# A change to a kernel

A Trainium2 kernel in raw Bass. Each change is traced through the code before it is run; then its result is given, and at the end why.

## The inputs

The reference program's inputs, by name, type and shape:

~~~text
L0_attn_x: float32 [8, 512, 128]
L0_attn_Wq: float32 [128, 128]
L0_attn_bq: float32 [128]
L0_attn_Wk: float32 [128, 128]
L0_attn_bk: float32 [128]
L0_attn_Wv: float32 [128, 128]
L0_attn_bv: float32 [128]
L0_attn_Wo: float32 [128, 128]
L0_attn_bo: float32 [128]
L0_ffn_W1: float32 [8, 128, 512]
L0_ffn_b1: float32 [8, 512]
L0_ffn_W2: float32 [8, 512, 128]
L0_ffn_b2: float32 [8, 128]
L0_ffn_Wr: float32 [128, 8]
L0_ffn_br: float32 [8]
L1_attn_Wq: float32 [128, 128]
L1_attn_Wk: float32 [128, 128]
L1_attn_Wv: float32 [128, 128]
L1_attn_Wo: float32 [128, 128]
L1_ffn_router_w: float32 [16, 128]
L1_ffn_router_b: float32 [16]
L1_ffn_w1: float32 [16, 128, 512]
L1_ffn_b1: float32 [16, 512]
L1_ffn_w2: float32 [16, 512, 128]
L1_ffn_b2: float32 [16, 128]
~~~

## The kernel

This version passes the check below. Parts that the changes do not touch are left out, as marked.

~~~python
from contextlib import ExitStack
import concourse.bass as bass
import numpy as np
from concourse import mybir
ALU = mybir.AluOpType
ACT = mybir.ActivationFunctionType
F32 = mybir.dt.float32
BF16 = mybir.dt.bfloat16
I32 = mybir.dt.int32
U32 = mybir.dt.uint32
AX_X = mybir.AxisListType.X
P = 128
D = 128
BATCHES, SEQ = 8, 512
TOKENS = BATCHES * SEQ
NT = TOKENS // P
GT = SEQ // P
NG = NT // GT
HEADS = 16
HD = D // HEADS
DFF = 512
FC = DFF // P
LN_EPS = 1e-5
CAPACITY = -(-5 * TOKENS * 2 // (4 * 16))
E0, S0 = 8, 2
E1, S1 = 16, CAPACITY // P
# ... lines 27 to 30 left out
REGION = TOKENS + S0 * P
SPARE = MOE[0]["tiles"] * S0 * P - PAIRS
ROW = D + 1
TAG = 65536.0
NEG = -3.0e38
WROW = FC * P + FC * D + FC + D
FFN0, ATTN, FFN1, LINATTN = range(4)
SUBLAYERS = [FFN0, ATTN, FFN0, FFN1, LINATTN, FFN1]
# ... lines 39 to 48 left out
V_RING = 3
# ... lines 50 to 53 left out
PAIR = 2
def constant_layout():
    at, out = 0, {}
    for name, n in [("ident", P), ("before", P), ("ones", P), ("tokid", NT), ("eoff", E1),
                    ("region", E1), ("jtab", 16), ("tile", MOE[0]["tiles"]),
# ... lines 59 to 95 left out
    at, out = 0, {}
# ... lines 97 to 100 left out
def build(nc, x_in, cst_in, w_in, ex0_in, ex1_in, out):
# ... lines 102 to 105 left out
    with ctx:
        def sb(name, shape, dt=F32):
            return ctx.enter_context(nc.sbuf_tensor(name, shape, dt))
        def sem(name):
            return ctx.enter_context(nc.semaphore(name))
        X = sb("X", [P, NT, D])
        CST = sb("CST", [P, CN])
        WT = sb("WT", [P, WN])
        BST = sb("BST", [P, NT, 6])
        LN = sb("LN", [P, 12, NT])
        MEAN, RSTD = LN[:, 0, :], LN[:, 1, :]
        YC = sb("YC", [P, 2, 2, GT, D])
        GATE = sb("GATE", [P, 2, NT])
        XS = sb("XS", [P, 2, GT, D])
        XT = sb("XT", [P, 2, SEQ])
        PS = ctx.enter_context(nc.psum_tensor("PS", [P, 8 * 512], F32))
        def bank(n, a=0, b=512):
            return PS[:, 512 * n + a:512 * n + b]
        def cst(name):
            a, n = CL[name]
            return CST[:, a:a + n]
        def wt(name):
            a, n = WL[name]
            return WT[:, a:a + n]
        ident = cst("ident")
# ... lines 131 to 149 left out
        cv = Carver()
        LG = cv([GT, E1])
        RT = [cv([GT, E1]) for _ in range(3)]
        OH = cv([2, GT, E1])
        PL = cv([2, GT, E1])
        MB = cv([2, GT, E1], BF16)
        SUM = cv([2, E1], BF16)
        SUMF = cv([E1])
        R1 = cv([20, NT])
        SLOT = cv([2, NT], U32)
# ... lines 160 to 168 left out
        XRB = cv([2, 2, GT, ROW])
        RKB = cv([2, GT * E0])
        shared = cv.at
        XR = cv([2, NT, ROW])
        WE = cv([RING, WROW])
        XP = cv([RING, S1, ROW])
        XPT = cv([PAIR, S1 * P])
        HT = cv([PAIR, FC, S1 * P])
# ... lines 177 to 182 stand in the diff
        KS = cv([QK_RING, 4, SEQ], BF16)
        QH = cv([HI_RING, 2, SEQ], BF16)
        KH = cv([HI_RING, 2, SEQ], BF16)
        PT = cv([2, 4, GT, SEQ])
        VA = cv([V_RING * GT, HEADS, HD + 1])
# ... lines 188 to 191 left out
        OT = cv([SEQ])
        RD = cv([GT, 4])
        AO = cv([GT, D])
        AT = cv([SEQ])
        QF = cv([2, SEQ])
        QT = cv([2, SEQ])
# ... lines 198 to 203 stand in the diff
        LKM = cv([2, GT, D])
        LKE = cv([2, GT, D])
        LKF = cv([2, GT, D])
        LV = cv([2, GT, D + 1])
        BD = cv([2, D + HEADS])
        LRD = cv([2, GT, HEADS])
        LDN = cv([2, GT, HEADS])
        LAO = cv([2, GT, D])
        LAT = cv([2, SEQ])
        ZERO = sb("ZERO", [P, S0, ROW])
        ones_bf = sb("ones_bf", [P, P], BF16)
        before_bf = sb("before_bf", [P, P], BF16)
        BUFS = [nc.dram_tensor("dispatched0", (E0 * REGION + SPARE, ROW), F32).ap(),
                nc.dram_tensor("dispatched1", (E1 * REGION, ROW), F32).ap()]
# ... lines 218 to 222 left out
        s_dve, s_pool_chain = sem("dve_step"), sem("pool_step")
        s_var, s_sd = sem("variance_ready"), sem("deviation_ready")
        s_xs, s_tr, s_xt = sem("xs_ready"), sem("xs_transposed"), sem("xt_ready")
        s_row = sem("rows_copied")
        s_batch = [sem(f"batch_dispatched{u}") for u in range(2)]
        s_stats, s_rk = sem("batch_stats_ready"), sem("ranks_copied")
        s_lg, s_lgc = sem("logits_done"), sem("logits_copied")
        s_gap, s_ex = sem("score_gap_ready"), sem("gap_exp_ready")
        s_sum = sem("choices_summed")
        s_mask, s_rank = sem("chosen_ready"), sem("ranks_done")
        s_counts, s_tiles, s_tails = sem("counts_done"), sem("tiles_ready"), sem("tails_cleared")
        s_slot, s_disp = sem("slots_ready"), sem("rows_dispatched")
# ... lines 235 to 240 left out
        s_yin = [sem(f"y_gathered{u}") for u in range(2)]
        s_comb = sem("group_combined")
        s_out = sem("out_stored")
        s_proj, s_rope, s_rot = sem("projected"), sem("rope_read"), sem("qk_roped")
        s_hi, s_r1, s_mid, s_lo = sem("hi_part"), sem("rest1"), sem("mid_part"), sem("lo_part")
# ... lines 246 to 261 left out
        s_ap, s_at, s_op, s_od = sem("ao_transposed"), sem("at_copied"), sem("wo_done"), sem("residual_done")
        s_lq, s_lqe, s_lqf = sem("lin_q_done"), sem("lin_q_exp"), sem("lin_q_ready")
        s_lk, s_lke, s_lkf = sem("lin_kv_done"), sem("lin_k_exp"), sem("lin_k_ready")
# ... lines 265 to 270 stand in the diff
        FFNS = [k for k in SUBLAYERS if k in (FFN0, FFN1)]
        def moe_of(f):
            return MOE[0 if FFNS[f] == FFN0 else 1]
        def first_kind(f):
            return sum(k == FFN0 for k in FFNS[:f])
# ... lines 276 to 284 left out
        def hidden_chunk(S, q):
            n = chunks_held(S)
            at = 2048 // n * (q % n)
# ... lines 288 to 297 stand in the diff
            return 0 <= n < NG
        class Chain:
            def __init__(self, eng, s):
                self.eng, self.s, self.n = eng, s, 0
            def __call__(self, ins):
                ins.then_inc(self.s, 1)
                self.n += 1
                self.eng.wait_ge(self.s, self.n)
            def many(self, *all_ins):
                for ins in all_ins:
                    ins.then_inc(self.s, 1)
                self.n += len(all_ins)
                self.eng.wait_ge(self.s, self.n)
        @block.sync
        def _(sp):
# ... lines 313 to 333 left out
            def fetches(L):
                for i in range(1, NG // 2):
                    fetch(L, i, 0)
                    fetch(L, i, 1)
            def moe(L):
# ... lines 339 to 342 left out
                S, tiles, ex = m["S"], m["tiles"], ex_in[SUBLAYERS[L] == FFN1]
                buf = BUFS[0 if S == S0 else 1]
                if S == S0:
                    sp.wait_ge(s_tiles, first_kind(f) + 1)
                    for e in range(E0):
                        end = sp.value_load(CNT[0:1, e:e + 1], min_val=e * REGION, max_val=e * REGION + TOKENS)
# ... lines 349 to 359 stand in the diff
                def load(i, c):
                    tau, r = i * RING + c, c % RING
                    if S == S0:
                        row = sp.value_load(TS[0:1, bass.ds(tau, 1)], min_val=0, max_val=E0 * REGION + SPARE - S0 * P)
                        e = sp.value_load(ET[0:1, bass.ds(tau, 1)], min_val=0, max_val=E0 - 1)
                    else:
                        row, e = tau * REGION, tau
                    if not (isinstance(i, int) and i == 0 and c < RING):
                        sp.wait_ge(s_yc, T0 + tau - (RING - 1))
# ... lines 369 to 380 left out
                for r in range(RING):
                    sp.wait_ge(s_yo[r], scattered0(f + 1, r))
                fetch(L, 0, 0)
# ... lines 384 to 389 stand in the diff
                                 QP[:, :, 0, :]).then_inc(s_qd, 16)
                def store_keys(b, n):
                    sp.dma_start(QKD[b, 1, PARTS * n:PARTS * n + PARTS].rearrange("a r t -> r a t"),
                                 QP[:, n, 1, :].unsqueeze(1).to_broadcast((P, PARTS, SEQ))).then_inc(s_qd, 16)
                def store(b):
                    sp.wait_ge(s_lo, b)
# ... lines 396 to 398 left out
                def store_first():
                    sp.wait_ge(s_lo0, 1)
# ... lines 401 to 425 left out
                for G in range(-EARLY, GROUPS):
                    b, g = G // 4, G % 4
                    if 0 <= G + 3 < GROUPS:
                        if g == 1:
                            sp.wait_ge(s_qd, STORES * (b + 2))
# ... lines 431 to 437 left out
                    elif g == 0 and batch(b + 1):
                        store(b + 1)
            for L, kind in enumerate(SUBLAYERS):
                if kind in (FFN0, FFN1):
# ... lines 442 to 447 stand in the diff
                t0 = i * (2 * GT) + u * GT
                sp.wait_ge(s_comb, i * 2 + (NG * ffn_of(L) + u + 1))
                sp.dma_start(res[:, bass.ds(t0, GT), :], X[:, bass.ds(t0, GT), :]).then_inc(s_out, 16)
# ... lines 451 to 456 left out
            sp.wait_ge(s_out, 16 * NG)
        @block.gpsimd
        def _(pool):
            nc.gpsimd.memset(ZERO[:, :, :], 0.0).then_inc(s_zero, 1)
            chain = Chain(pool, s_pool_chain)
            def moe(L):
                f = ffn_of(L)
                m, T0 = moe_of(f), TILES0[ffn_of(L)]
                S, tiles = m["S"], m["tiles"]
# ... lines 466 to 480 left out
                def scatter(i, c):
# ... lines 482 to 484 left out
                    for s in range(S):
                        pool.indirect_dma_start(YK, bass.IndirectOffsetOnAxis(ap=ID[:, r, s:s + 1], axis=0),
                                                YS[:, r, s, :], None).then_inc(s_yo[r], 16)
                whole = tiles // RING
                for i in range(0, whole):
                    for c in range(RING):
# ... lines 491 to 496 stand in the diff
                    pool.wait_ge(s_st1, b + 1)
                    deviation(cols).then_inc(s_rs1, 1)
                def rotate(b):
# ... lines 500 to 503 left out
                    pool.wait_ge(s_mid, b)
# ... lines 505 to 518 left out
            def deviation(cols):
# ... lines 520 to 543 left out
                    pool.tensor_scalar(rows[:, k, :, D], cst("tokid")[:, cols], TAG * (f + 1) + k * TOKENS, None,
                                       ALU.add).then_inc(s_pool_chain, 1)
# ... lines 546 to 552 left out
            def route_send(L, r):
# ... lines 554 to 563 left out
                more = pool.tensor_tensor(SUM[:, 1 - u, 0:E], SUM[:, u, 0:E], SUMF[:, 0:E], ALU.add)
# ... lines 565 to 569 left out
                chain(pool.tensor_tensor(w, w, cst("region")[:, 0:E].unsqueeze(1).to_broadcast((P, GT, E)), ALU.add))
# ... lines 571 to 576 left out
                pool.tensor_copy(SLOT[:, :, cols], R1[:, 9:11, cols]).then_inc(s_slot, 1)
                pool.wait_ge(s_slot, n)
                pool.wait_ge(s_row, n)
                for j in range(GT):
                    for k in range(2):
                        pool.indirect_dma_start(BUFS[0], bass.IndirectOffsetOnAxis(ap=SLOT[:, k, t0 + j:t0 + j + 1], axis=0),
                                                rows[:, k, j, :], None).then_inc(s_batch[u], 16)
            for L, kind in enumerate(SUBLAYERS):
                if kind in (FFN0, FFN1):
# ... lines 586 to 591 stand in the diff
                if i is None and not fused(L) and not hidden_route(L):
                    act.wait_ge(s_var, dev0(L) + 1)
                    act.activation(LN[:, 7, :], LN[:, 6, :], ACT.Sqrt).then_inc(s_sd, 1)
                elif i is not None and fused(L):
                    act.wait_ge(s_var, i * 2 + (dev0(L) + u + 1))
                    cols = bass.ds(i * (2 * GT) + u * GT, GT)
                    act.activation(LN[:, 7, cols], LN[:, 6, cols], ACT.Sqrt).then_inc(s_sd, 1)
            def transposed_group(L, i, u):
                act.wait_ge(s_tr, i * 2 + (rows0(L) + u + 1))
                act.activation(XT[:, u, :], bank(u), ACT.Copy).then_inc(s_xt, 1)
            def moe(L):
                f = ffn_of(L)
                m, T0 = moe_of(f), TILES0[ffn_of(L)]
                S, tiles = m["S"], m["tiles"]
# ... lines 606 to 609 left out
                def rows(i, u, more=True):
# ... lines 611 to 640 left out
            def attention(L):
                def front_rows(b):
                    act.wait_ge(s_tr, rows0(L) + b + 1)
                    act.activation(XT[:, 0, :], bank(7), ACT.Copy).then_inc(s_xt, 1)
# ... lines 645 to 660 left out
                def batch_rows(r):
                    act.wait_ge(s_tr2, r + 1)
                    act.activation(XT[:, 1, :], bank(7), ACT.Copy).then_inc(s_xt2, 1)
                def ranks(r):
                    act.wait_ge(s_rank, NG * ffn_of(L + 1) + r + 1)
                    act.activation(RKB[:, r % 2, :], bank(7, 0, GT * E0), ACT.Copy).then_inc(s_rk, 1)
# ... lines 667 to 682 left out
                def out_rows(b):
                    act.wait_ge(s_ap, b + 1)
                    act.activation(AT[:, :], bank(7), ACT.Copy).then_inc(s_at, 1)
                def step(G, j):
# ... lines 687 to 709 left out
                    if j == 1 and g == 0 and batch(b + 1) and b + 1 > 0:
                        middle_part(b + 1)
                first_parts()
                for G in range(4 - EARLY, GROUPS + LATE):
# ... lines 714 to 753 stand in the diff
                elif kind == ATTN:
                    attention(L)
                else:
                    linear(L)
        @block.tensor
        def _(pe):
            pe.wait_ge(s_cst, 16)
            pe.wait_ge(s_wt, 16)
            def transpose_group(L, i, u):
                pe.wait_ge(s_xs, i * 2 + (rows0(L) + u + 1))
                for j in range(GT):
                    mm = pe.transpose(bank(u, P * j, P * j + P), XS[:, u, j, :], ident)
                mm.then_inc(s_tr, 1)
            def moe(L):
                f = ffn_of(L)
                m, T0 = moe_of(f), TILES0[ffn_of(L)]
                E, S, tiles = m["E"], m["S"], m["tiles"]
                wr = wt("r0" if SUBLAYERS[L] == FFN0 else "r1")
                N = S * P
                def logits(i, u):
                    pe.wait_ge(s_xt, i * 2 + (rows0(L) + u + 1))
                    if not (isinstance(i, int) and i == 0):
                        pe.wait_ge(s_lgc, i * 2 + (NG * f + u - 1))
                    for j in range(GT):
                        mm = pe.matmul(bank(2 + u, E * j, E * j + E), XT[:, u, P * j:P * j + P], wr,
                                       start=True, stop=True)
                    mm.then_inc(s_lg, 1)
# ... lines 781 to 847 left out
                def steps(i):
                    for c in range(1, RING + 1):
                        turn(i, c + 1)
                        hidden(i, c)
                        outputs(i, c - 1)
# ... lines 853 to 861 left out
            def attention(L):
                def turn_front(b):
                    pe.wait_ge(s_xs, rows0(L) + b + 1)
                    for a in range(GT):
                        mm = pe.transpose(bank(7, P * a, P * a + P), XS[:, b % 2, a, :], ident)
                    mm.then_inc(s_tr, 1)
# ... lines 868 to 916 left out
                def turn_out(b):
                    pe.wait_ge(s_td, 4 * b + 4)
                    for a in range(GT):
                        mm = pe.transpose(bank(7, P * a, P * a + P), AO[:, a, :], ident)
                    mm.then_inc(s_ap, 1)
                def project(b):
                    pe.wait_ge(s_at, b + 1)
                    for a in range(GT):
                        mm = pe.matmul(bank(7, P * a, P * a + P), AT[:, P * a:P * a + P], wt("wo"),
                                       start=True, stop=True)
                    mm.then_inc(s_op, 1)
                fr = ffn_of(L + 1)
                def turn_rows(r):
                    pe.wait_ge(s_xs2, r + 1)
                    for a in range(GT):
                        mm = pe.transpose(bank(7, P * a, P * a + P), XRB[:, r % 2, 0, a, 0:D], ident)
                    mm.then_inc(s_tr2, 1)
# ... lines 934 to 1016 left out
                pe.wait_ge(s_xt, rows0(L) + 1)
                for n in range(4):
                    pe.matmul(bank(n), wt(("wq", "wqr", "wk", "wkr")[n]), XT[:, 0, :], start=True, stop=True)\
                      .then_inc(s_proj, 1)
                read = (s_xt, rows0(L) + 1)
                for G in range(4 - EARLY, GROUPS + LATE):
# ... lines 1023 to 1100 stand in the diff
                elif kind == ATTN:
                    attention(L)
                else:
                    linear(L)
        @block.vector
        def _(dve):
            chain = Chain(dve, s_dve)
            def group_stats(t0):
                for j in range(GT):
                    ins = dve.bn_stats(BST[:, bass.ds(t0 + j, 1), :].rearrange("p a b -> p (a b)"),
                                       X[:, bass.ds(t0 + j, 1), :].rearrange("p a b -> p (a b)"))
                return ins
# ... lines 1113 to 1157 left out
            def scale(L, i, u, steps):
                if fused(L):
                    scaling(L, bass.ds(i * (2 * GT) + GT * u, GT), i * 2 + u, steps)
            def front_steps(L):
                return (7 if L == 0 else 8) + 5 if fused(L) else 0
            def normalise(L, i, u, *waits):
                for s, n in waits:
                    dve.wait_ge(s, n)
                for j in range(GT):
                    t = i * (2 * GT) + (GT * u + j)
                    ins = dve.tensor_scalar(XS[:, u, j, :], X[:, bass.ds(t, 1), :].rearrange("p a b -> p (a b)"),
                                            MEAN[:, bass.ds(t, 1)], RSTD[:, bass.ds(t, 1)],
                                            ALU.subtract, ALU.mult)
                ins.then_inc(s_xs, 1)
# ... lines 1172 to 1174 left out
                E, S, tiles = m["E"], m["S"], m["tiles"]
# ... lines 1176 to 1179 left out
                        dve.tensor_scalar(XR[:, k, :, D], cst("tokid"), tag + k * TOKENS, None, ALU.add)\
# ... lines 1181 to 1196 left out
                    def best(k, scores):
                        m_, i_ = r[k][:, bass.ds(t0, GT)], r[2 + k][:, bass.ds(t0, GT)]
                        steps(dve.tensor_reduce(m_, scores, AX_X, ALU.max))
                        steps(dve.tensor_tensor(w[0], scores, m_.unsqueeze(2).to_broadcast((P, GT, E)), ALU.is_equal))
                        steps(dve.tensor_tensor(w[1], w[0], every("eoff"), ALU.mult))
                        steps(dve.tensor_reduce(i_, w[1], AX_X, ALU.min))
                        steps(dve.tensor_tensor(oh[k], every("eoff"), i_.unsqueeze(2).to_broadcast((P, GT, E)),
                                                ALU.is_equal))
# ... lines 1205 to 1257 left out
                    dve.tensor_tensor(CNT[:, :], n_e, cst("region")[:, 0:E], ALU.add).then_inc(s_dve, 1)
# ... lines 1259 to 1338 left out
            def attention(L):
# ... lines 1340 to 1423 left out
                def residual(b):
                    dve.wait_ge(s_op, b + 1)
                    xb = X[:, b * GT:b * GT + GT, :]
                    dve.tensor_tensor(xb, bank(7).rearrange("p (a b) -> p a b", a=GT), xb, ALU.add)\
                       .then_inc(s_od, 1)
                    dve.wait_ge(s_od, b + 1)
                    chain(dve.tensor_tensor(xb, xb, wt("bo").unsqueeze(1).to_broadcast((P, GT, D)), ALU.add))
                    group_stats(b * GT).then_inc(s_stats, 1)
# ... lines 1432 to 1509 left out
                low_first(1)
                for G in range(4 - EARLY, GROUPS + LATE):
                    for j in range(4):
# ... lines 1513 to 1586 stand in the diff
            dve.tensor_copy(before_bf[:, :], cst("before"))
            chain(dve.tensor_copy(ones_bf[:, :], cst("ones")))
            for L, kind in enumerate(SUBLAYERS):
# ... lines 1590 to 1592 left out
                elif kind == ATTN:
                    attention(L)
                else:
# ... lines 1596 to 1602 stand in the diff
    from concourse import mybir as _mybir
    from concourse.bass_utils import run_bass_kernel_spmd as _run
    a = {k: np.asarray(v) for k, v in inputs.items()}
# ... lines 1606 to 1645 left out
~~~

## The check

Each version is built for the chip and then run in the instruction-level simulator with its race detector on. The run must end, and the outputs must be finite and agree with the reference within bounds. A version can fail by a data race, a semaphore race, a deadlock, NaN or inf, wrong values, a read of memory that it has not written, or a refusal by the build. The simulator fills memory that was never written with NaN and refuses most reads of bytes that still belong to an earlier tile. The race detector takes semaphore waits and drains, with what follows from them, as order. Queue order serves between TensorE's matmuls and transposes, except in the row-tile case below; on another engine it does not order a compute instruction's write after an earlier compute instruction's read, whatever the distance. It also counts as data races, when nothing orders them, two engines on one PSUM bank and 32-partition quadrant, reads included; two matmuls from different row tiles of one tiling mode into one bank and quadrant; and two Pool instructions in which different Q7 cores both read or both write the same 16 partitions, the cores being counted from each operand's start partition. A wait on an engine's compute instruction covers its earlier compute instructions. Most reads of SBUF or PSUM bytes last written under another tensor's name are refused, padding included.

## Change 1, to the kernel above

~~~diff
--- before.py
+++ after.py
@@ -177,6 +177,7 @@
         YS = cv([RING, S1, D])
         IDF = cv([RING, 3, S1])
         ID = cv([RING, S1], U32)
+        behind = cv.at
         cv = Carver()
         cv.at = shared
         QS = cv([QK_RING, 4, SEQ], BF16)
@@ -198,6 +199,7 @@
         QR = cv([2, SEQ])
         QP = cv([PARTS, 2, SEQ], BF16)
         cv = Carver()
+        cv.at = behind
         LQM = cv([2, SEQ])
         LQE = cv([2, SEQ])
         LQF = cv([2, SEQ])
@@ -265,6 +267,12 @@
         s_lv, s_kv, s_bd = sem("lin_v_ready"), sem("kv_done"), sem("kv_masked")
         s_ln, s_lao, s_la, s_lat = sem("lin_num_done"), sem("lin_out_ready"), sem("lin_out_t"), sem("lin_at_copied")
         s_lo2, s_lres = sem("lin_wo_done"), sem("lin_residual_done")
+        s_l1v, s_l1d, s_l1x = sem("lin_variance_ready"), sem("lin_deviation_ready"), sem("lin_rows_ready")
+        s_l1t, s_l1c = sem("lin_rows_turned"), sem("lin_rows_copied")
+        s_l2v, s_l2d, s_l2x = sem("next_variance_ready"), sem("next_deviation_ready"), sem("next_rows_ready")
+        s_l2t, s_l2c = sem("next_rows_turned"), sem("next_rows_copied")
+        s_l1m, s_l2m = sem("lin_rows_centred"), sem("next_rows_centred")
+        s_lmin, s_pl = sem("negative_part_ready"), sem("ranks_read")
         block = ctx.enter_context(nc.Block())
         def ffn_of(L):
             return sum(k in (FFN0, FFN1) for k in SUBLAYERS[:L])
@@ -288,10 +296,12 @@
             return PS[:, at:at + S * P]
         def fused(L):
             return L == 0 or SUBLAYERS[L - 1] in (FFN0, FFN1) and SUBLAYERS[L] in FUSED
+        def under_attention(L):
+            return L > 0 and SUBLAYERS[L - 1] == ATTN
         def hidden_route(L):
-            return L > 0 and SUBLAYERS[L - 1] == ATTN
+            return L > 0 and SUBLAYERS[L - 1] in (ATTN, LINATTN)
         def dev0(L):
-            return sum(0 if hidden_route(j) or SUBLAYERS[j] == ATTN else NG if fused(j) else 1 for j in range(L))
+            return sum(0 if hidden_route(j) or SUBLAYERS[j] in (ATTN, LINATTN) else NG if fused(j) else 1 for j in range(L))
         def rows0(L):
             return NG * sum(not hidden_route(j) for j in range(L))
         def batch(n):
@@ -349,11 +359,11 @@
                         sp.dma_start(buf[bass.ds(end, S0 * P), :].rearrange("(p r) c -> p r c", p=P),
                                      ZERO[:, :, :]).then_inc(s_tails, 16)
                     sp.wait_ge(s_tails, 16 * E0 * (first_kind(f) + 1))
-                if hidden_route(L):
+                if under_attention(L):
                     for u in range(2):
                         sp.wait_ge(s_batch[u], 16 * 2 * GT * (NG // 2))
                 else:
-                    sp.wait_ge(s_disp, 16 * 2 * NT * sum(k in (FFN0, FFN1) and not hidden_route(j)
+                    sp.wait_ge(s_disp, 16 * 2 * NT * sum(k in (FFN0, FFN1) and not under_attention(j)
                                                          for j, k in enumerate(SUBLAYERS[:L + 1])))
                 if f == 0:
                     sp.wait_ge(s_cleared, CLEARED)
@@ -384,6 +394,8 @@
                 fetch(L, 0, 1)
                 if L + 1 < len(SUBLAYERS) and not fused(L + 1):
                     fetches(L)
+            def linear(L):
+                fetches(L - 1)
             def attention(L):
                 def store_queries(b, n):
                     sp.dma_start(QKD[b, 0, PARTS * n:PARTS * n + PARTS].rearrange("a r t -> r a t"),
@@ -442,6 +454,8 @@
                     moe(L)
                 elif kind == ATTN:
                     attention(L)
+                else:
+                    linear(L)
             L = len(SUBLAYERS) - 1
             res = out.rearrange("(t p) d -> p t d", p=P)
             def deliver(i, u):
@@ -491,6 +505,35 @@
                         scatter(i, c)
                 for c in range(RING * whole, tiles):
                     scatter(0, c)
+            def linear(L):
+                f = ffn_of(L + 1)
+                pool.wait_ge(s_l1v, 1)
+                chain(pool.memset(LN[:, 7, :], -0.5))
+                def deviation_of(b, s_in, s_out):
+                    a = [LN[:, k, b * GT:b * GT + GT] for k in range(12)]
+                    pool.wait_ge(s_in, b + 1)
+                    chain(pool.tensor_tensor(a[9], a[6], a[7], ALU.pow))
+                    chain(pool.tensor_tensor(a[10], a[9], a[9], ALU.mult))
+                    chain(pool.tensor_tensor(a[11], a[10], a[6], ALU.mult))
+                    chain(pool.tensor_scalar(a[10], a[11], -0.5, 1.5, ALU.mult, ALU.add))
+                    pool.tensor_tensor(a[1], a[9], a[10], ALU.mult).then_inc(s_out, 1)
+                def dispatch(r, half):
+                    pool.wait_ge(s_row, NG * f + r + 1)
+                    pool.wait_ge(s_slot, NG * f + r + 1)
+                    for j in range(2 * half, 2 * half + 2):
+                        t = r * GT + j
+                        for k in range(2):
+                            pool.indirect_dma_start(BUFS[1], bass.IndirectOffsetOnAxis(ap=SLOT[:, k, t:t + 1], axis=0),
+                                                    XR[:, k, t, :], None).then_inc(s_disp, 16)
+                for i in range(-1, NG + 2):
+                    if batch(i - 2):
+                        dispatch(i - 2, 0)
+                    if batch(i + 1):
+                        deviation_of(i + 1, s_l1v, s_l1d)
+                    if batch(i - 2):
+                        dispatch(i - 2, 1)
+                    if batch(i):
+                        deviation_of(i, s_l2v, s_l2d)
             def attention(L):
                 def deviations(b):
                     cols = slice(b * GT, b * GT + GT)
@@ -586,6 +629,8 @@
                     moe(L)
                 elif kind == ATTN:
                     attention(L)
+                else:
+                    linear(L)
         @block.scalar
         def _(act):
             def deviation(L, i=None, u=0):
@@ -714,40 +759,76 @@
                     for j in range(4):
                         step(G, j)
             def linear(L):
-                deviation(L)
-                def front(i, u):
-                    n = i * 2 + (u + 1)
-                    act.wait_ge(s_lq, n)
-                    act.activation(LQE[:, u], bank(4), ACT.Exp).then_inc(s_lqe, 1)
-                    act.wait_ge(s_lk, n)
-                    if not (isinstance(i, int) and i == 0):
-                        act.wait_ge(s_kv, n - 2)
-                    act.activation(LV[:, u, :, 0:D],
-                                   PS[:, 1024:2048].rearrange("p (a b) -> p a b", a=GT)[:, :, D:2 * D],
-                                   ACT.Copy).then_inc(s_lv, 1)
-                    act.activation(LKE[:, u],
-                                   PS[:, 1024:2048].rearrange("p (a b) -> p a b", a=GT)[:, :, 0:D],
-                                   ACT.Exp).then_inc(s_lke, 1)
-                def back(i, u):
-                    n = i * 2 + (u + 1)
-                    act.wait_ge(s_la, n)
-                    act.activation(LAT[:, u], bank(7), ACT.Copy).then_inc(s_lat, 1)
-                def both(i, u, i2, u2, more=True):
-                    front(i, u)
-                    if more:
-                        transposed_group(L, i + u, 1 - u)
-                    back(i2, u2)
-                transposed_group(L, 0, 0)
-                transposed_group(L, 0, 1)
-                front(0, 0)
-                both(0, 1, 0, 0)
-                for i in range(1, NG // 2 - 1):
-                    both(i, 0, i - 1, 1)
-                    both(i, 1, i, 0)
-                i = NG // 2 - 1
-                both(i, 0, i - 1, 1)
-                both(i, 1, i, 0, False)
-                back(i, 1)
+                f = ffn_of(L + 1)
+                def centre(rows, b, s, s_mid):
+                    act.wait_ge(s, b + 1)
+                    for j in range(GT):
+                        t = b * GT + j
+                        ins = act.activation(rows[:, j, 0:D], X[:, t, :], ACT.Identity, bias=LN[:, 8, t:t + 1])
+                    ins.then_inc(s_mid, 1)
+                def scale(rows, b, s_mid, s_in, s_out):
+                    act.wait_ge(s_mid, b + 1)
+                    act.wait_ge(s_in, b + 1)
+                    for j in range(GT):
+                        t = b * GT + j
+                        ins = act.activation(rows[:, j, 0:D], rows[:, j, 0:D], ACT.Identity, scale=RSTD[:, t:t + 1])
+                    ins.then_inc(s_out, 1)
+                def front_centre(b):
+                    if b >= 2:
+                        act.wait_ge(s_l1t, b - 1)
+                    centre(XS[:, b % 2], b, s_l1v, s_l1m)
+                def front_scale(b):
+                    scale(XS[:, b % 2], b, s_l1m, s_l1d, s_l1x)
+                def front_rows(b):
+                    act.wait_ge(s_l1t, b + 1)
+                    if b > 0:
+                        act.wait_ge(s_lk, b)
+                    act.activation(XT[:, 0, :], bank(0), ACT.Copy).then_inc(s_l1c, 1)
+                def features(b):
+                    u = b % 2
+                    kv = PS[:, 1024:2048].rearrange("p (a b) -> p a b", a=GT)
+                    act.wait_ge(s_lq, b + 1)
+                    if b >= 2:
+                        act.wait_ge(s_lqf, b - 1)
+                    act.activation(LQM[:, u], bank(1), ACT.Relu, scale=-1.0).then_inc(s_lmin, 1)
+                    act.wait_ge(s_lk, b + 1)
+                    if b >= 2:
+                        act.wait_ge(s_kv, b - 1)
+                    act.activation(LV[:, u, :, 0:D], kv[:, :, D:2 * D], ACT.Copy).then_inc(s_lv, 1)
+                    act.activation(LKM[:, u], kv[:, :, 0:D], ACT.Relu, scale=-1.0).then_inc(s_lmin, 1)
+                    act.wait_ge(s_lmin, 2 * b + 2)
+                    act.activation(LQE[:, u], LQM[:, u], ACT.Exp, scale=-1.0).then_inc(s_lqe, 1)
+                    act.activation(LKE[:, u], LKM[:, u], ACT.Exp, scale=-1.0).then_inc(s_lke, 1)
+                def out_rows(b):
+                    act.wait_ge(s_la, b + 1)
+                    act.activation(LAT[:, b % 2], bank(7), ACT.Copy).then_inc(s_lat, 1)
+                def batch_centre(r):
+                    centre(XR[:, 0, r * GT:r * GT + GT], r, s_l2v, s_l2m)
+                def batch_scale(r):
+                    scale(XR[:, 0, r * GT:r * GT + GT], r, s_l2m, s_l2d, s_l2x)
+                def batch_rows(r):
+                    act.wait_ge(s_l2t, r + 1)
+                    if r > 0:
+                        act.wait_ge(s_lg, NG * f + r)
+                    act.activation(XT[:, 1, :], bank(0), ACT.Copy).then_inc(s_l2c, 1)
+                def second_rows(r):
+                    act.wait_ge(s_l2x, r + 1)
+                    act.activation(XR[:, 1, r * GT:r * GT + GT, 0:D], XR[:, 0, r * GT:r * GT + GT, 0:D], ACT.Copy)\
+                       .then_inc(s_row, 1)
+                for i in range(-1, NG + 1):
+                    if batch(i - 1):
+                        batch_centre(i - 1)
+                        batch_scale(i - 1)
+                        batch_rows(i - 1)
+                        second_rows(i - 1)
+                    if batch(i + 1):
+                        front_centre(i + 1)
+                    if batch(i):
+                        out_rows(i)
+                    if batch(i + 1):
+                        front_scale(i + 1)
+                        front_rows(i + 1)
+                        features(i + 1)
             for L, kind in enumerate(SUBLAYERS):
                 if kind in (FFN0, FFN1):
                     moe(L)
@@ -1023,78 +1104,100 @@
                     for j in range(4):
                         read = step(G, j, read)
             def linear(L):
-                KVb = PS[:, 1024:2048].rearrange("p (a b) -> p a b", a=GT)
-                def f1(i, u):
-                    transpose_group(L, i, u)
-                def f2(i, u):
-                    n = i * 2 + (u + 1)
-                    pe.wait_ge(s_xt, n + rows0(L))
-                    pe.matmul(bank(4), wt("lq"), XT[:, u, :], start=True, stop=True).then_inc(s_lq, 1)
-                def f3(i, u):
-                    n = i * 2 + (u + 1)
-                    if not (isinstance(i, int) and i == 0 and u == 0):
-                        pe.wait_ge(s_lv, n - 1)
-                        pe.wait_ge(s_lkf, n - 1)
+                f = ffn_of(L + 1)
+                def turn_front(b):
+                    pe.wait_ge(s_l1x, b + 1)
+                    if b >= 2:
+                        pe.wait_ge(s_l2c, b - 1)
                     for j in range(GT):
-                        mm = pe.matmul(KVb[:, j, :], XT[:, u, P * j:P * j + P], wt("lkv"), start=True, stop=True)
+                        mm = pe.transpose(bank(0, P * j, P * j + P), XS[:, b % 2, j, :], ident)
+                    mm.then_inc(s_l1t, 1)
+                def queries(b):
+                    pe.wait_ge(s_l1c, b + 1)
+                    if b > 0:
+                        pe.wait_ge(s_lqf, b)
+                    pe.matmul(bank(1), wt("lq"), XT[:, 0, :], start=True, stop=True).then_inc(s_lq, 1)
+                def keys_values(b):
+                    if b > 0:
+                        pe.wait_ge(s_lkf, b)
+                    for j in range(GT):
+                        mm = pe.matmul(PS[:, 1024 + 256 * j:1280 + 256 * j], XT[:, 0, P * j:P * j + P], wt("lkv"),
+                                       start=True, stop=True)
                     mm.then_inc(s_lk, 1)
-                def b1(i, u):
-                    n = i * 2 + (u + 1)
-                    pe.wait_ge(s_lkf, n)
-                    pe.wait_ge(s_lv, n)
-                    pe.wait_ge(s_lqf, n)
+                def sums(b):
+                    pe.wait_ge(s_lkf, b + 1)
+                    pe.wait_ge(s_lv, b + 1)
+                    if b >= 2:
+                        pe.wait_ge(s_pl, b - 1)
                     for j in range(GT):
-                        mm = pe.matmul(bank(4, 0, D + 1), LKF[:, u, j, :], LV[:, u, j, :],
+                        mm = pe.matmul(bank(4, 0, D + 1), LKF[:, b % 2, j, :], LV[:, b % 2, j, :],
                                        start=(j == 0), stop=(j == GT - 1))
                     mm.then_inc(s_kv, 1)
-                def b2(i, u):
-                    n = i * 2 + (u + 1)
-                    pe.wait_ge(s_bd, n)
+                def numerators(b):
+                    pe.wait_ge(s_bd, b + 1)
+                    pe.wait_ge(s_lqf, b + 1)
+                    if b > 0:
+                        pe.wait_ge(s_lao, b)
                     for j in range(GT):
                         mm = pe.matmul(PS[:, 2560 + 256 * j:2560 + 256 * j + D + HEADS],
-                                       LQF[:, u, P * j:P * j + P], BD[:, u, :], start=True, stop=True)
+                                       LQF[:, b % 2, P * j:P * j + P], BD[:, b % 2, :], start=True, stop=True)
                     mm.then_inc(s_ln, 1)
-                def b3(i, u):
-                    n = i * 2 + (u + 1)
-                    pe.wait_ge(s_lao, n)
+                def turn_out(b):
+                    pe.wait_ge(s_lao, b + 1)
+                    if b > 0:
+                        pe.wait_ge(s_lres, b)
                     for j in range(GT):
-                        mm = pe.transpose(bank(7, P * j, P * j + P), LAO[:, u, j, :], ident)
+                        mm = pe.transpose(bank(7, P * j, P * j + P), LAO[:, b % 2, j, :], ident)
                     mm.then_inc(s_la, 1)
-                def b4(i, u):
-                    n = i * 2 + (u + 1)
-                    pe.wait_ge(s_lat, n)
+                def project(b):
+                    pe.wait_ge(s_lat, b + 1)
                     for j in range(GT):
-                        mm = pe.matmul(bank(7, P * j, P * j + P), LAT[:, u, P * j:P * j + P], wt("lo"),
+                        mm = pe.matmul(bank(7, P * j, P * j + P), LAT[:, b % 2, P * j:P * j + P], wt("lo"),
                                        start=True, stop=True)
                     mm.then_inc(s_lo2, 1)
-                def both(i, u, i2, u2, more=True):
-                    b1(i2, u2)
-                    pe.wait_ge(s_bd, i2 * 2 + (u2 + 1))
-                    f2(i, u)
-                    b2(i2, u2)
-                    f3(i, u)
-                    if more:
-                        f1(i + u, 1 - u)
-                    if not (isinstance(i2, int) and i2 == 0 and u2 == 0):
-                        pe.wait_ge(s_lres, i2 * 2 + u2)
-                    b3(i2, u2)
-                    b4(i2, u2)
-                f1(0, 0)
-                f1(0, 1)
-                f2(0, 0)
-                f3(0, 0)
-                both(0, 1, 0, 0)
-                for i in range(1, NG // 2 - 1):
-                    both(i, 0, i - 1, 1)
-                    both(i, 1, i, 0)
-                i = NG // 2 - 1
-                both(i, 0, i - 1, 1)
-                both(i, 1, i, 0, False)
-                b1(i, 1)
-                b2(i, 1)
-                pe.wait_ge(s_lres, NG - 1)
-                b3(i, 1)
-                b4(i, 1)
+                def turn_rows(r):
+                    pe.wait_ge(s_l2x, r + 1)
+                    pe.wait_ge(s_l1c, min(r + 2, NG))
+                    for j in range(GT):
+                        mm = pe.transpose(bank(0, P * j, P * j + P), XR[:, 0, r * GT + j, 0:D], ident)
+                    mm.then_inc(s_l2t, 1)
+                def logits(r):
+                    pe.wait_ge(s_l2c, r + 1)
+                    pe.wait_ge(s_bd, min(r + 2, NG))
+                    for j in range(GT):
+                        mm = pe.matmul(bank(4, E1 * j, E1 * j + E1), XT[:, 1, P * j:P * j + P], wt("r1"),
+                                       start=True, stop=True)
+                    mm.then_inc(s_lg, 1)
+                def ranks(r):
+                    pe.wait_ge(s_mask, NG * f + r + 1)
+                    m_ = MB[:, r % 2].rearrange("p a b -> p (a b)")
+                    pe.matmul(bank(4, 0, GT * E1), before_bf[:, :], m_, start=True, stop=False)
+                    for j in range(GT - 1):
+                        pe.matmul(bank(4, E1 * (j + 1), E1 * GT).rearrange("p (a b) -> p a b", b=E1), ones_bf[:, :],
+                                  m_[:, E1 * j:E1 * j + E1].unsqueeze(1).to_broadcast((P, GT - 1 - j, E1)),
+                                  start=False, stop=False)
+                    pe.matmul(bank(4, 0, GT * E1).rearrange("p (a b) -> p a b", b=E1), ones_bf[:, :],
+                              SUM[:, r % 2].unsqueeze(1).to_broadcast((P, GT, E1)), start=False, stop=True)\
+                      .then_inc(s_rank, 1)
+                for i in range(-1, NG + 1):
+                    if batch(i):
+                        sums(i)
+                    if batch(i - 1):
+                        turn_rows(i - 1)
+                    if batch(i):
+                        numerators(i)
+                    if batch(i - 1):
+                        logits(i - 1)
+                    if batch(i):
+                        turn_out(i)
+                        project(i)
+                    if batch(i + 1):
+                        turn_front(i + 1)
+                    if batch(i - 1):
+                        ranks(i - 1)
+                    if batch(i + 1):
+                        queries(i + 1)
+                        keys_values(i + 1)
             for L, kind in enumerate(SUBLAYERS):
                 if kind in (FFN0, FFN1):
                     moe(L)
@@ -1513,74 +1616,125 @@
                         step(G, j)
                 dve.wait_ge(s_od, NG)
             def linear(L):
-                KVb = PS[:, 1024:2048].rearrange("p (a b) -> p a b", a=GT)
-                def f1(i, u):
-                    if isinstance(i, int) and i == 0:
-                        normalise(L, i, u)
+                f, E = ffn_of(L + 1), E1
+                for k in range(2):
+                    dve.tensor_scalar(XR[:, k, :, D], cst("tokid"), TAG * (f + 1) + k * TOKENS, None, ALU.add)\
+                       .then_inc(s_dve, 1)
+                    chain.n += 1
+                chain(dve.memset(SUM[:, 0], 0.0))
+                chain(dve.memset(LV[:, :, :, D:D + 1], 1.0))
+                def gather(b, k):
+                    g = ffn_of(L - 1)
+                    if k == 0:
+                        dve.wait_ge(s_yin[b % 2], 32 * (NG // 2 * g + b // 2 + 1))
+                    for j in range(GT):
+                        t = b * GT + j
+                        ins = dve.scalar_tensor_tensor(out=X[:, t, :], in0=YC[:, b % 2, k, j, :],
+                                                       scalar=GATE[:, k, t:t + 1], in1=X[:, t, :],
+                                                       op0=ALU.mult, op1=ALU.add)
+                    if k == 0:
+                        chain(ins)
                     else:
-                        normalise(L, i, u, (s_tr, i * 2 + (rows0(L) + u - 1)))
-                def f2(i, u, steps):
-                    n = i * 2 + (u + 1)
-                    dve.wait_ge(s_lqe, n)
-                    steps(dve.tensor_scalar(LQM[:, u], LQE[:, u], 1.0, None, ALU.min))
-                    if not (isinstance(i, int) and i == 0):
-                        dve.wait_ge(s_ln, n - 2)
-                    dve.scalar_tensor_tensor(out=LQF[:, u], in0=bank(4), scalar=0.0, in1=LQM[:, u],
-                                             op0=ALU.max, op1=ALU.add).then_inc(s_lqf, 1)
-                def f3(i, u, steps):
-                    n = i * 2 + (u + 1)
-                    dve.wait_ge(s_lke, n)
-                    steps(dve.tensor_scalar(LKM[:, u], LKE[:, u], 1.0, None, ALU.min))
-                    dve.scalar_tensor_tensor(out=LKF[:, u], in0=KVb[:, :, 0:D], scalar=0.0, in1=LKM[:, u],
-                                             op0=ALU.max, op1=ALU.add).then_inc(s_lkf, 1)
-                def b1(i, u):
-                    n = i * 2 + (u + 1)
-                    dve.wait_ge(s_kv, n)
-                    dve.tensor_tensor(BD[:, u, 0:D], bank(4, 0, D), cst("blockmask"), ALU.mult)
-                    dve.tensor_scalar(BD[:, u, D:D + HEADS], cst("headmask"), bank(4, D, D + 1), None, ALU.mult)\
+                        ins.then_inc(s_comb, 1)
+                        dve.wait_ge(s_comb, NG * g + b + 1)
+                def moments(b, s):
+                    t0 = b * GT
+                    a = [LN[:, k, t0:t0 + GT] for k in range(12)]
+                    chain(group_stats(t0))
+                    chain.many(*[dve.bn_aggr(LN[:, 0:10:9, t], BST[:, t, :]) for t in range(t0, t0 + GT)])
+                    dve.tensor_scalar(a[8], a[0], -1.0, None, ALU.mult)
+                    dve.tensor_scalar(a[6], a[9], LN_EPS, None, ALU.add).then_inc(s, 1)
+                def features(b):
+                    u = b % 2
+                    dve.wait_ge(s_lqe, b + 1)
+                    if b >= 2:
+                        dve.wait_ge(s_ln, b - 1)
+                    dve.scalar_tensor_tensor(out=LQF[:, u], in0=bank(1), scalar=1.0, in1=LQE[:, u],
+                                             op0=ALU.add, op1=ALU.max).then_inc(s_lqf, 1)
+                    dve.wait_ge(s_lke, b + 1)
+                    if b >= 2:
+                        dve.wait_ge(s_kv, b - 1)
+                    dve.scalar_tensor_tensor(out=LKF[:, u],
+                                             in0=PS[:, 1024:2048].rearrange("p (a b) -> p a b", a=GT)[:, :, 0:D],
+                                             scalar=1.0, in1=LKE[:, u], op0=ALU.add, op1=ALU.max).then_inc(s_lkf, 1)
+                def by_head(b):
+                    dve.wait_ge(s_kv, b + 1)
+                    dve.tensor_tensor(BD[:, b % 2, 0:D], bank(4, 0, D), cst("blockmask"), ALU.mult)
+                    dve.tensor_scalar(BD[:, b % 2, D:D + HEADS], cst("headmask"), bank(4, D, D + 1), None, ALU.mult)\
                        .then_inc(s_bd, 1)
-                def b2(i, u, steps):
-                    n = i * 2 + (u + 1)
+                def divide(b):
+                    u = b % 2
                     num = PS[:, 2560:2560 + 256 * GT].rearrange("p (a b) -> p a b", a=GT)
-                    dve.wait_ge(s_ln, n)
-                    steps(dve.tensor_scalar(LDN[:, u], num[:, :, D:D + HEADS], 1e-6, None, ALU.add))
-                    steps(dve.reciprocal(LRD[:, u], LDN[:, u]))
+                    dve.wait_ge(s_ln, b + 1)
+                    chain(dve.tensor_scalar(LDN[:, u], num[:, :, D:D + HEADS], 1e-6, None, ALU.add))
+                    chain(dve.reciprocal(LRD[:, u], LDN[:, u]))
                     dve.tensor_tensor(LAO[:, u].rearrange("p a (h d) -> p a h d", h=HEADS),
                                       num[:, :, 0:D].rearrange("p a (h d) -> p a h d", h=HEADS),
                                       LRD[:, u].unsqueeze(3).to_broadcast((P, GT, HEADS, HD)), ALU.mult)\
                        .then_inc(s_lao, 1)
-                def b4(i, u, steps):
-                    n = i * 2 + (u + 1)
-                    dve.wait_ge(s_lo2, n)
-                    t0 = i * (2 * GT) + GT * u
-                    xb = X[:, bass.ds(t0, GT), :]
+                def residual(b):
+                    xb = X[:, b * GT:b * GT + GT, :]
+                    dve.wait_ge(s_lo2, b + 1)
                     dve.tensor_tensor(xb, bank(7).rearrange("p (a b) -> p a b", a=GT), xb, ALU.add)\
                        .then_inc(s_lres, 1)
-                    dve.wait_ge(s_lres, n)
-                    steps(group_stats(t0))
-                def both(i, u, i2, u2, steps, more=True):
-                    b1(i2, u2)
-                    f2(i, u, steps)
-                    b2(i2, u2, steps)
-                    if more:
-                        f1(i + u, 1 - u)
-                    f3(i, u, steps)
-                    b4(i2, u2, steps)
-                f1(0, 0)
-                f1(0, 1)
-                chain(dve.memset(LV[:, :, :, D:D + 1], 1.0))
-                f2(0, 0, chain)
-                f3(0, 0, chain)
-                both(0, 1, 0, 0, chain)
-                for i in range(1, NG // 2 - 1):
-                    both(i, 0, i - 1, 1, chain)
-                    both(i, 1, i, 0, chain)
-                i = NG // 2 - 1
-                both(i, 0, i - 1, 1, chain)
-                both(i, 1, i, 0, chain, False)
-                b1(i, 1)
-                b2(i, 1, chain)
-                b4(i, 1, chain)
+                    dve.wait_ge(s_lres, b + 1)
+                    moments(b, s_l2v)
+                lg = LG[:, :, 0:E]
+                w = [RT[k][:, :, 0:E] for k in range(3)]
+                oh = [OH[:, k, :, 0:E] for k in range(2)]
+                eoff = cst("eoff").unsqueeze(1).to_broadcast((P, GT, E))
+                def choose(r):
+                    u, n, cols = r % 2, NG * f + r + 1, slice(r * GT, r * GT + GT)
+                    R = [R1[:, k, cols] for k in range(4)]
+                    def best(k, scores):
+                        chain(dve.tensor_reduce(R[k], scores, AX_X, ALU.max))
+                        chain(dve.tensor_tensor(w[0], scores, R[k].unsqueeze(2).to_broadcast((P, GT, E)),
+                                                ALU.is_equal))
+                        chain(dve.tensor_tensor(w[1], w[0], eoff, ALU.mult))
+                        chain(dve.tensor_reduce(R[2 + k], w[1], AX_X, ALU.min))
+                        chain(dve.tensor_tensor(oh[k], eoff, R[2 + k].unsqueeze(2).to_broadcast((P, GT, E)),
+                                                ALU.is_equal))
+                    dve.wait_ge(s_lg, n)
+                    dve.tensor_tensor(lg, bank(4, 0, GT * E).rearrange("p (a b) -> p a b", a=GT),
+                                      wt("rb1").rearrange("p (a b) -> p a b", a=GT), ALU.add).then_inc(s_lgc, 1)
+                    dve.wait_ge(s_lgc, n)
+                    best(0, lg)
+                    chain(dve.scalar_tensor_tensor(out=w[2], in0=oh[0], scalar=NEG, in1=lg,
+                                                   op0=ALU.mult, op1=ALU.add))
+                    best(1, w[2])
+                    m_ = MB[:, u].rearrange("p a b -> p (a b)").rearrange("p (a b) -> p a b", a=GT)
+                    dve.tensor_tensor(m_, oh[0], oh[1], ALU.add).then_inc(s_mask, 1)
+                    dve.wait_ge(s_mask, n)
+                    chain(dve.tensor_reduce(SUMF[:, 0:E], m_.rearrange("p a b -> p b a"), AX_X, ALU.add))
+                    chain(dve.tensor_tensor(SUM[:, 1 - u, 0:E], SUM[:, u, 0:E], SUMF[:, 0:E], ALU.add))
+                def place(r):
+                    n, cols = NG * f + r + 1, slice(r * GT, r * GT + GT)
+                    dve.wait_ge(s_rank, n)
+                    dve.tensor_tensor(w[0], bank(4, 0, GT * E).rearrange("p (a b) -> p a b", a=GT),
+                                      cst("region").unsqueeze(1).to_broadcast((P, GT, E)), ALU.add).then_inc(s_pl, 1)
+                    dve.wait_ge(s_pl, r + 1)
+                    chain(dve.tensor_tensor(PL[:, :, :, 0:E], OH[:, :, :, 0:E],
+                                            w[0].unsqueeze(1).to_broadcast((P, 2, GT, E)), ALU.mult))
+                    chain(dve.tensor_reduce(R1[:, 9:11, cols], PL[:, :, :, 0:E], AX_X, ALU.add))
+                    dve.tensor_copy(SLOT[:, :, cols], R1[:, 9:11, cols]).then_inc(s_slot, 1)
+                for i in range(-1, NG + 1):
+                    if batch(i):
+                        features(i)
+                    if batch(i + 1):
+                        gather(i + 1, 0)
+                    if batch(i):
+                        by_head(i)
+                    if batch(i + 1):
+                        gather(i + 1, 1)
+                        moments(i + 1, s_l1v)
+                    if batch(i):
+                        divide(i)
+                    if batch(i - 1):
+                        choose(i - 1)
+                    if batch(i):
+                        residual(i)
+                    if batch(i - 1):
+                        place(i - 1)
             dve.wait_ge(s_x[0], 16)
             dve.wait_ge(s_cst, 16)
             dve.wait_ge(s_wt, 16)
@@ -1596,7 +1750,7 @@
                     linear(L)
 CLEARED = 16 * (E1 + SPARE // (S0 * P))
 STORES = 16 * 2 * PARTS
-FUSED = (ATTN, FFN1)
+FUSED = (ATTN, FFN1, LINATTN)
 LOADS = 16 * 2
 def kernel(**inputs):
     import concourse.bacc as _bacc
~~~

### Trace

1. The diff in order.
   - Carver: the linear buffers LQM to LAT start at `behind`, after ID, instead of at 0.
   - Semaphores: s_l1*, s_l2*, s_lmin and s_pl are new.
   - Helpers: `under_attention` is new. `hidden_route(5)` becomes true and `dev0` skips LINATTN.
   - SP: the s_disp/s_batch choice uses `under_attention`; `linear` calls `fetches(L - 1)`.
   - Pool: `linear` computes deviations in LN rows 1, 7, 9, 10, 11 and dispatches XR into BUFS[1].
   - ACT, PE and DVE: `linear` is rewritten on banks 0 to 7, with XS, XT, XR, MB, SUM, R1 and SLOT.
   - FUSED gains LINATTN.

2. Carving. XR must stay live while the linear buffers are used. From `behind` they clear XR, WE, XP and YS, so an early weight load for layer 5 cannot hit them. They add about 39 KB above ID. RING, CN, WN and the arena's size are left out, so the total cannot be formed.

3. Counts on SP. Layer 5 waits `s_disp` for 16*64 times the FFN layers not under attention (0, 3, 5), which is 3. Linear's Pool issues 8 batches * 4 * 2 = 64 DMAs, so that third share is met. `fused(4)` is now true, so moe(3) leaves i=1..3 to `linear`. `gather(b)` waits s_yin[b%2] for 32*(4*2+b//2+1) and raises s_comb to 16+b+1: b=0 gives 288 and 17, b=7 gives 384 and 24. Line 313 on, with fetch's own waits, is left out.

4. Does the first DVE write to XR column D race with layer 3's dispatch reads? SP waited the full s_disp before layer 3's loads. The expert results go through YS to scatters, then the fetches, but the DVE write precedes gather's s_yin wait. DVE's own expert steps in moe(3) consume the loaded tiles (s_yc gates later loads), so they follow SP's wait. Their lines are left out; the printed lines show no unordered path.

5. LN columns serve twice. First `moments(b)` writes rows 0, 9, 8 and 6. Pool waits s_l1v, rewrites 9, 10 and 11, then writes 1. ACT reads 8 and 1. The second `moments(b)` follows s_lo2, which follows PE's turn of s_l1x, which follows s_l1d. So every Pool write and ACT read of these columns is earlier. Row 7 is set once by Pool after s_l1v and chained. `LN[:, 0:10:9, t]` is rows 0 and 9, matching mean and variance. The row 8 write has no increment, but the next DVE instruction carries s_l1v and covers it. One Newton step on v^-0.5 gives RSTD. All operands are SBUF, so Pool may read them.

6. Bank 0. b=0: turn_front(0), ACT front_rows(0), then queries(0) waits s_l1c 1. i=1: turn_rows(0) waits s_l1c 2, logits(0) waits s_l2c, and turn_front(2) waits s_l2c 1. End: turn_rows(7) waits s_l1c 8; batch_rows(6) was closed by logits(6) on s_l2c 7. No reader is overtaken.

7. Bank 4 holds sums, logits and ranks. In trip i, sums(i) waits s_pl >= i-1, which is place(i-2), the last reader. logits(i-1) waits s_bd >= i+1, so by_head(i) has read. At i=8 the min gives 8. ranks(i-1) waits s_mask, after DVE read the logits for s_lgc. At i=1 sums needs no s_pl because no ranks ran before. Each `start=True` clears the bank's `has_written` bits, not its data, as the Trainium skill's PSUM page states. Does an open group lose its sum? sums and ranks each run to their stop with no other bank 4 matmul between, so no.

8. Other banks. Bank 1: ACT Relu, then s_lqe, then DVE, then s_lqf b before queries(b). Banks 2-3: ACT reads precede s_lke, DVE waits it, and keys_values waits s_lkf. Banks 5-6: s_lao b. Bank 7: transpose, ACT copy (s_lat), project, residual (s_lres), next transpose. ACT and DVE never read one bank unordered.

9. Double buffers at b=2. LQM[0] is rewritten by ACT after s_lqf 1, which follows LQE(0). LKM[0] and LV[0] are rewritten after s_kv 1. LQF waits s_ln 1. BD[0] is free because divide(0) waited s_ln 1; LAO and LRD because residual(0) waited s_lo2 1. LAT is covered by s_la. XS[0] waits s_l1t 1; XT[:, 0] waits s_lk, XT[:, 1] waits s_lg. All close.

10. Routing state. MB[u] is reused at r+2; place(r) waited s_rank. choose(r) writes SUM[1-u], last read by ranks(r-1), closed by place(r-1). ranks(r) reads SUM[u], completed before s_mask(r). RT, LG and R1 uses are chained. Rank slices for j=0,1,2 are 48, 32 and 16 columns, matching the broadcasts. XR rows: batch_scale, then s_l2x, second_rows raises s_row; Pool waits s_row and s_slot, and s_slot also covers column D. Whether s_row and s_slot had reached exactly 24 before layer 4 rests on left-out lines; attention's Pool also waits both at one `n`.

11. Could the five queues lock in trip i=1? DVE features(1) needs ACT of trip 0. gather(2) needs SP only. PE sums(1), then turn_rows(0) after ACT batch_scale(0), which needs Pool's s_l2d 1 from trip 0. ACT front_centre(2) needs moments(2), before divide(1) on DVE. turn_out(1) needs divide(1), and project needs ACT out_rows(1), next in line. choose(0) needs logits(0), before turn_out. residual(1) needs project. turn_front(2) needs front_scale, from Pool's deviation_of(2), issued before Pool waits for residual(1). ranks(0) then feeds place(0). At i=-1 and i=8 the guards drop matching halves. No cycle.

12. Values. max(x+1, exp(-relu(-x))) equals x+1 for x>0 and exp(x) below, the same feature as before. LV column D is set to 1 and s_lkf covers it for sums. Tags use f=3 and stay exact in fp32. In-place ACT scaling waits s_mid.

13. Layer 5 with `hidden_route` true needs gates from R1 rows 0 and 1, filled for all 32 columns by choose. Its branches are partly left out, and it uses static regions, so no tile table is needed from counts.

14. Nothing found fails. The riskiest access is bank 4's three-way sharing, closed by `pe.wait_ge(s_pl, b - 1)` and `pe.wait_ge(s_bd, min(r + 2, NG))`. Residual doubt lies in unseen space and left-out moe branches. The forecast is a pass.

Verdict before the run: it passes the check (chance of passing: 77 in 100).

### Result

The version failed with a data race.

~~~text
PsumBankConflict: PSUM bank conflict (core 0): PE WRITE(PS) and the earlier DVE READ(PS) both use PSUM bank 4, partitions 0-31, and nothing orders them: the earlier instruction is DVE instruction #2488 and engine PE is only synchronized with DVE instructions through #2487.
Prior Instruction I-20484 : DVE TensorTensor wait:S[ranks_done]>=31 out=[dt.float32@arena_set+64:[[40320, 128], [1, 64]]] in=[dt.float32@PS_set+2048:[[4096, 128], [1, 64]], dt.float32@CST_set+432:[[1790, 128], [0, 4], [1, 16]]] op=AluOpType.add  update:S[ranks_read]++1
Current Instruction I-15114 :  PE Matmult wait:S[kv_masked]>=8 out=[dt.float32@PS_set+2048:[[4096, 128], [1, 16]]] in=[dt.float32@WT_set+1288:[[1660, 128], [1, 16]], dt.float32@XT_set+512:[[1024, 128], [1, 128]]] start_tensor_calc=True stop_tensor_calc=True tile_size=(128, 128) tile_position=(0, 0) 
~~~

## Trying a fix

The PE write is the first matmul of `logits(7)`: it waits kv_masked >= 8 and writes 16 columns of bank 4. The earlier DVE read is the first instruction of `place(6)`, since ranks_done >= 31 is 24 + 6 + 1. In trips 1 to 7 `sums(i)` stands before `logits(i - 1)` and waits `s_pl` for i - 1, which covers `place(i - 2)`. In trip 8 `batch(i)` drops `sums`. `min(r + 2, NG)` then gives s_bd 8, raised by `by_head(7)` in DVE's trip 7, before `residual(7)` and `place(6)`. The s_l2x chain reaches only `residual(7)`'s moments, #2487. The change's `logits` thus lacks a wait for `place(r - 1)`, which is s_pl >= r. It belongs in `logits`, whose matmul overwrites the ranks. Bank 0's tail already has its s_l1c and s_l2c waits.

~~~diff
--- before.py
+++ after.py
@@ -1165,4 +1165,6 @@
                     pe.wait_ge(s_l2c, r + 1)
                     pe.wait_ge(s_bd, min(r + 2, NG))
+                    if r > 0:
+                        pe.wait_ge(s_pl, r)
                     for j in range(GT):
                         mm = pe.matmul(bank(4, E1 * j, E1 * j + E1), XT[:, 1, P * j:P * j + P], wt("r1"),
~~~

`place(6)` raises s_pl to 7, so `logits(7)` now follows its read; for r from 1 to 6 the wait repeats what `sums(r + 1)` already had. No cycle arises: `place(6)` needs `ranks(6)`, which PE issued in trip 7, and `residual(7)`, whose project PE also issued then. The remaining risk is what the first fault hid: trip 8's last steps and layer 5, whose branches for a hidden route are partly left out. Chance of passing: 86 in 100.

The patched version passed the check.

The pass confirms that the wait on `s_pl` orders `logits(7)` after `place(6)` and the check found no further fault behind it; the patched version was not run on a chip. The patch cures the fault and gives up no part of the change, since for r from 1 to 6 it adds no order. One correction to the cause: `sums(1)` waits for no `s_pl`, by `if b >= 2:`, and needs none.

## Why change 1 failed

The rule that decides is the check's: two engines on one PSUM bank and quadrant need an order between them, even for accesses to different columns. The Trainium skill's PSUM page agrees: a TensorE write and a VectorE access there at once is a hardware error. Before the change, the linear layer ran no `logits` or `ranks`, so bank 4 had no such reader.

On a chip, overlap could raise it and corrupt the slots of batch 6. The chain after `residual(7)` may usually let the read finish first, but nothing guarantees it (not run).

The trace in hindsight. Step 7 went wrong. It stated the rule for the middle trips, where `sums(i)` waits `s_pl`, then wrote "At i=8 the min gives 8" and stopped. It assumed that the clamped `s_bd` wait still protected the bank, without asking which bank 4 reader came last or whether `sums` was still issued. The printed guard `if batch(i):` before `sums(i)` answered the second question, and the order of DVE's trip 7 the first.

Step 11 noted that "At i=-1 and i=8 the guards drop matching halves", but tested this only for deadlock. The drop also removed a wait that another stage relied on. Step 14 named the right risk, bank 4, and closed it with two lines of which the first is not executed in the last trip and the second comes too early there. The recounted values in steps 3 and 6 hold.

To carry over. In a software pipeline whose stages share one PSUM bank, redo the drain trip by hand. Where a guard skips a stage, list the waits that go with it, and check that a clamped wait such as `min(r + 2, NG)`, or some other wait, still orders the next write after the bank's last reader.
